# One-hot construction for the edge-count windows shared between the Vector and Scalar engines, with separate ready counts and unrolled leading windows

A Trainium2 kernel in raw Bass, reviewed for correctness before it was run.

## The reference

~~~python
import numpy as np
import jax
import jax.numpy as jnp
def _softmax(x, axis=-1):
    return jax.nn.softmax(x, axis=axis)
def _gelu(x):
    return jax.nn.gelu(x, approximate=True)
def _silu(x):
    return jax.nn.silu(x)
def _sigmoid(x):
    return jax.nn.sigmoid(x)
def _layernorm(x, axis=-1, eps=1e-05):
    m = jnp.mean(x, axis=axis, keepdims=True)
    v = jnp.var(x, axis=axis, keepdims=True)
    return (x - m) / jnp.sqrt(v + eps)
def _scatter_add(tgt, idx, src, axis=0):
    return tgt.at[idx].add(src)
def _segment_sum(src, seg, n):
    return jax.ops.segment_sum(src, seg, n)
kernel_name = 'mk_gnn_resnorm_d2_gnn_r16_1235fe'
def setup_inputs(seed: int=0):
    np.random.seed(seed)
    _w = jnp.asarray
    def _rec_inputs():
        import jax
        import jax.numpy as jnp
        _gk = jax.random.key(seed)
        x = -0.0003019 + 1 * jax.random.normal(jax.random.fold_in(_gk, 1), (625, 1024), jnp.float32)
        src = jax.random.randint(jax.random.fold_in(_gk, 2), (20000,), 0, 625, jnp.int32)
        dst = jax.random.randint(jax.random.fold_in(_gk, 3), (20000,), 0, 625, jnp.int32)
        _o = jnp.argsort(dst, stable=True)
        src = src[_o]
        dst = dst[_o]
        edge_type_2 = jax.random.randint(jax.random.fold_in(_gk, 12), (20000,), 0, 2, jnp.int32)
        edge_type_8 = jax.random.randint(jax.random.fold_in(_gk, 13), (20000,), 0, 8, jnp.int32)
        return (x, src, dst, edge_type_2, edge_type_8)
    x, src, dst, edge_type_2, edge_type_8 = _rec_inputs()
    def _L0_gnn_setup():
        import jax, jax.numpy as jnp
        import numpy as np
        D_MODEL = 1024
        D_FF = 286
        NUM_REL = 2
        EPS = 1e-06
        def t5_layer_norm(x, weight):
            var = jnp.mean(jnp.square(x.astype(jnp.float32)), axis=-1, keepdims=True)
            return weight * (x * jax.lax.rsqrt(var + EPS))
        def rgcn_conv(x, edge_index, edge_type, W_rel, W_root, bias):
            N = x.shape[0]
            src, dst = (edge_index[0], edge_index[1])
            h_src = x[src]
            out = x @ W_root + bias
            for r in range(NUM_REL):
                w = (edge_type == r).astype(x.dtype)
                msg = h_src @ W_rel[r] * w[:, None]
                sums = jax.ops.segment_sum(msg, dst, num_segments=N)
                cnt = jax.ops.segment_sum(w, dst, num_segments=N)
                out = out + sums / jnp.maximum(cnt, 1.0)[:, None]
            return out
        key = jax.random.key(seed)
        ks = jax.random.split(key, 8)
        N, E = (1250, 20000)
        hidden_states = jax.random.normal(ks[0], (N, D_MODEL), dtype=jnp.float32)
        edge_index = jax.random.randint(ks[1], (2, E), 0, N, dtype=jnp.int64)
        edge_type = jax.random.randint(ks[2], (E,), 0, NUM_REL, dtype=jnp.int64)
        ln_weight = jnp.ones((D_MODEL,), dtype=jnp.float32)
        W_rel = jax.random.normal(ks[3], (NUM_REL, D_MODEL, D_FF), dtype=jnp.float32) * (1.0 / np.sqrt(D_MODEL))
        W_root = jax.random.normal(ks[4], (D_MODEL, D_FF), dtype=jnp.float32) * (1.0 / np.sqrt(D_MODEL))
        conv_bias = jnp.zeros((D_FF,), dtype=jnp.float32)
        wo_weight = jax.random.normal(ks[5], (D_FF, D_MODEL), dtype=jnp.float32) * (1.0 / np.sqrt(D_FF))
        return {'hidden_states': hidden_states, 'edge_index': edge_index, 'edge_type': edge_type, 'ln_weight': ln_weight, 'W_rel': W_rel, 'W_root': W_root, 'conv_bias': conv_bias, 'wo_weight': wo_weight}
    _L0_gnn_all = _L0_gnn_setup()
    _L0_gnn_in = {k: v for k, v in _L0_gnn_all.items() if k in ('ln_weight', 'W_rel', 'W_root', 'conv_bias', 'wo_weight')}
    del _L0_gnn_all
    def _L1_gnn_setup():
        import jax, jax.numpy as jnp
        import numpy as np
        N, D, R, E = (625, 1024, 8, 5000)
        def _rgcn(x, edge_index, edge_type, weight, root, bias):
            src, dst = (edge_index[0], edge_index[1])
            msgs = x[src]
            out = x @ root + bias
            n = x.shape[0]
            for r in range(weight.shape[0]):
                mask = (edge_type == r).astype(x.dtype)
                sums = jax.ops.segment_sum(msgs * mask[:, None], dst, num_segments=n)
                cnt = jax.ops.segment_sum(mask, dst, num_segments=n)
                mean = sums / jnp.maximum(cnt, 1.0)[:, None]
                out = out + mean @ weight[r]
            return out
        key = jax.random.key(seed)
        ks = jax.random.split(key, 8)
        s = 1.0 / np.sqrt(D)
        x = jax.random.normal(ks[0], (N, D), dtype=jnp.float32)
        edge_index = jax.random.randint(ks[1], (2, E), 0, N, dtype=jnp.int64)
        edge_type = jax.random.randint(ks[2], (E,), 0, R, dtype=jnp.int64)
        weight = jax.random.normal(ks[3], (R, D, D), dtype=jnp.float32) * s
        root = jax.random.normal(ks[4], (D, D), dtype=jnp.float32) * s
        bias = jnp.zeros((D,), dtype=jnp.float32)
        w_gate = jax.random.normal(ks[5], (2 * D, D), dtype=jnp.float32) * (1.0 / np.sqrt(2 * D))
        b_gate = jnp.zeros((D,), dtype=jnp.float32)
        return {'x': x, 'edge_index': edge_index, 'edge_type': edge_type, 'weight': weight, 'root': root, 'bias': bias, 'w_gate': w_gate, 'b_gate': b_gate}
    _L1_gnn_all = _L1_gnn_setup()
    _L1_gnn_in = {k: v for k, v in _L1_gnn_all.items() if k in ('weight', 'root', 'bias', 'w_gate', 'b_gate')}
    del _L1_gnn_all
    return {'x': x, 'src': src, 'dst': dst, 'edge_type_2': edge_type_2, 'edge_type_8': edge_type_8, 'L0_gnn_ln_weight': _L0_gnn_in['ln_weight'], 'L0_gnn_W_rel': _L0_gnn_in['W_rel'], 'L0_gnn_W_root': _L0_gnn_in['W_root'], 'L0_gnn_conv_bias': _L0_gnn_in['conv_bias'], 'L0_gnn_wo_weight': _L0_gnn_in['wo_weight'], 'L1_gnn_weight': _L1_gnn_in['weight'], 'L1_gnn_root': _L1_gnn_in['root'], 'L1_gnn_bias': _L1_gnn_in['bias'], 'L1_gnn_w_gate': _L1_gnn_in['w_gate'], 'L1_gnn_b_gate': _L1_gnn_in['b_gate']}
def reference(x, src, dst, edge_type_2, edge_type_8, L0_gnn_ln_weight, L0_gnn_W_rel, L0_gnn_W_root, L0_gnn_conv_bias, L0_gnn_wo_weight, L1_gnn_weight, L1_gnn_root, L1_gnn_bias, L1_gnn_w_gate, L1_gnn_b_gate):
    import jax
    import jax.numpy as jnp
    def _L0_gnn_ref(hidden_states, edge_index, edge_type, ln_weight, W_rel, W_root, conv_bias, wo_weight):
        import jax, jax.numpy as jnp
        import numpy as np
        D_MODEL = 1024
        D_FF = 286
        NUM_REL = 2
        EPS = 1e-06
        def t5_layer_norm(x, weight):
            var = jnp.mean(jnp.square(x.astype(jnp.float32)), axis=-1, keepdims=True)
            return weight * (x * jax.lax.rsqrt(var + EPS))
        def rgcn_conv(x, edge_index, edge_type, W_rel, W_root, bias):
            N = x.shape[0]
            src, dst = (edge_index[0], edge_index[1])
            h_src = x[src]
            out = x @ W_root + bias
            for r in range(NUM_REL):
                w = (edge_type == r).astype(x.dtype)
                msg = h_src @ W_rel[r] * w[:, None]
                sums = jax.ops.segment_sum(msg, dst, num_segments=N)
                cnt = jax.ops.segment_sum(w, dst, num_segments=N)
                out = out + sums / jnp.maximum(cnt, 1.0)[:, None]
            return out
        norm_x = t5_layer_norm(hidden_states, ln_weight)
        y = jax.nn.elu(rgcn_conv(norm_x, edge_index, edge_type, W_rel, W_root, conv_bias))
        y = y @ wo_weight
        return hidden_states + y
    def _L1_gnn_ref(x, edge_index, edge_type, weight, root, bias, w_gate, b_gate):
        import jax, jax.numpy as jnp
        import numpy as np
        N, D, R, E = (625, 1024, 8, 5000)
        def _rgcn(x, edge_index, edge_type, weight, root, bias):
            src, dst = (edge_index[0], edge_index[1])
            msgs = x[src]
            out = x @ root + bias
            n = x.shape[0]
            for r in range(weight.shape[0]):
                mask = (edge_type == r).astype(x.dtype)
                sums = jax.ops.segment_sum(msgs * mask[:, None], dst, num_segments=n)
                cnt = jax.ops.segment_sum(mask, dst, num_segments=n)
                mean = sums / jnp.maximum(cnt, 1.0)[:, None]
                out = out + mean @ weight[r]
            return out
        u = _rgcn(x, edge_index, edge_type, weight, root, bias)
        z = jnp.concatenate([u, x], axis=1) @ w_gate + b_gate
        h = jnp.tanh(u) * z + x * (1.0 - z)
        return h
    edge_index = jnp.stack([src, dst])
    x = _layernorm(x + _L0_gnn_ref(x, edge_index, edge_type_2, L0_gnn_ln_weight, L0_gnn_W_rel, L0_gnn_W_root, L0_gnn_conv_bias, L0_gnn_wo_weight), axis=-1)
    x = _layernorm(x + _L1_gnn_ref(x, edge_index, edge_type_8, L1_gnn_weight, L1_gnn_root, L1_gnn_bias, L1_gnn_w_gate, L1_gnn_b_gate), axis=-1)
    return x
_drawn_inputs = setup_inputs
def setup_inputs(seed=0):
    import zlib
    import numpy as np
    out = dict(_drawn_inputs(seed))
    spreads = {'L0_gnn_ln_weight': (1.0, 0.2),
     'L0_gnn_conv_bias': (0.0, 0.1),
     'L1_gnn_bias': (0.0, 0.1),
     'L1_gnn_b_gate': (0.0, 0.1)}
    factors = {}
    for name, (base, spread) in spreads.items():
        noise = np.random.default_rng([zlib.crc32(name.encode()), seed]).standard_normal(out[name].shape)
        drawn = base * np.exp(spread * noise) if base else spread * noise
        out[name] = jnp.asarray(drawn.astype(out[name].dtype))
    for name, factor in factors.items():
        out[name] = (out[name] * factor).astype(out[name].dtype)
    return out
~~~

## The kernel before

This version passed the check below.

Parts that the change does not touch are left out, as marked.

~~~python
from contextlib import ExitStack
import concourse.bass as bass
from concourse import mybir
ALU = mybir.AluOpType
ACT = mybir.ActivationFunctionType
AX = mybir.AxisListType
F32 = mybir.dt.float32
F16 = mybir.dt.float16
I32 = mybir.dt.int32
RMAX = bass.bass_isa.ReduceOp.max
P = 128
NODES, D = 625, 1024
NT = -(-NODES // P)
NPAD = NT * P
TAIL = NODES - (NT - 1) * P
DC = D // P
HALF = D // 2
F = 286
FC = -(-F // P)
FPAD = FC * P
R0, R1 = 2, 8
EDGES = 20000
EC = 125
CH = EDGES // EC
CP = CH // 2
WIN = 14
NWIN = -(-NODES // WIN)
WPAD = NPAD - NWIN * WIN
WCOLS = WIN * (R0 + R1)
MEET = 5
PAIRS = 3
RING = 2 * PAIRS
BLOCKS0 = (1, 1, 1, 1)
BLOCKS = (2, 2, 2, 2)
AHEAD = NWIN - sum(BLOCKS0) - (NT - 1) * sum(BLOCKS)
FIRST = AHEAD + BLOCKS0[0] + BLOCKS0[1]
TOP = 13
EXP_MASK = 0x7F800000
EXP_ONE = 1 << 23
EXP_LEAST = 27
X_GAIN = 2.0 ** 9
PROD_GAIN = 2.0 ** -17
EPS_RMS, EPS_LN = 1e-6, 1e-5
U_W0, U_WO, U_ROOT, U_REL = 0, 1, 2, 4
F3 = (1 + R0) * F
FH = F3 // 2
U_GX = U_REL + 2 * R1
U_GU = U_GX + 2
UNITS = U_GU + 2
def build(nc, x_d, src_d, dst_d, t2_d, t8_d, lnw_d, wrel_d, wroot_d, cb_d, wo_d,
          w1_d, root_d, b1_d, wg_d, bg_d, out_d):
    with ExitStack() as ctx:
        def sb(name, shape, dt):
            return ctx.enter_context(nc.sbuf_tensor(name, shape, dt))
        def ps(name, shape, dt):
            return ctx.enter_context(nc.psum_tensor(name, shape, dt))
        def sem(name):
            return ctx.enter_context(nc.semaphore(name))
        x = sb("x", [P, NT, D], F32)
        u_mem = sb("u_mem", [P, NT * D], F32)
        xT = sb("xT", [P, 2, DC, NPAD], F16)
        stage = sb("stage", [P, 2, DC * HALF], F32)
        wsplit = sb("wsplit", [P, 2, 2, DC * HALF], F16)
        p_mem = sb("p_mem", [P, 2 * NT * HALF], F32)
        c_mem = sb("c_mem", [P, R1 * NT * NPAD], F16)
        vec = sb("vec", [P, D], F32)
        convb = sb("convb", [P, F], F32)
        ident = sb("ident", [P, P], F32)
        iota_src = sb("iota_src", [P, NPAD], F16)
        iota_win = sb("iota_win", [P, WCOLS], F16)
        win_base = sb("win_base", [P, NWIN], F32)
        keyT = sb("keyT", [EC, CH, 3], F32)
        ones = sb("ones", [P, 1], F16)
        eps = sb("eps", [P, 3], F32)
        table = sb("table", [1, NWIN, 5], I32)
        most = sb("most", [1, 1], I32)
        rcnt0 = sb("rcnt0", [P, R0, NT], F32)
# ... lines 78 to 99 left out
        u = u_mem[:, :].rearrange("p (t d) -> p t d", t=NT)
        w_cnt = R0 * NT * NPAD // 2
        cnt2 = u_mem[:, 0:w_cnt].bitcast(F16).rearrange("p (r s n) -> p r s n", r=R0, s=NT)
        acc0 = u_mem[:, w_cnt:w_cnt + NT * FPAD].rearrange("p (t f) -> p t f", t=NT)
        cnt8 = c_mem[:, :].rearrange("p (r s n) -> p r s n", r=R1, s=NT)
        us = c_mem[:, 0:2 * NT * D].bitcast(F32).rearrange("p (t d) -> p t d", t=NT)
        uT = c_mem[:, 2 * NT * D:4 * NT * D].rearrange("p (a c n) -> p a c n", a=2, c=DC)
        gate_land = c_mem[:, 4 * NT * D:4 * NT * D + DC * HALF]
        w_src = RING * 2 * NPAD // 2
        src_mem = p_mem[0:EC, 0:w_src].bitcast(F16)
        win_mem = p_mem[0:EC, w_src:w_src + RING * WCOLS].bitcast(F16)
        ring_src = src_mem.rearrange("p (q e n) -> p q e n", q=RING, e=2)
        ring_win = win_mem.rearrange("p (q e n) -> p q e n", q=RING, e=2)
        oh_src = src_mem[:, 0:2 * MEET * NPAD].rearrange("p (b k n) -> p b k n", b=2, k=MEET)
        oh_win = win_mem[:, 0:2 * MEET * WCOLS].rearrange("p (b k n) -> p b k n", b=2, k=MEET)
        st_mem = stage[:, :, :].rearrange("p s w -> p (s w)")
        w_q = NT * R0 * F // 2
        q_part = [st_mem[:, a * w_q:(a + 1) * w_q].bitcast(F16).rearrange("p (s f) -> p s f", s=NT) for a in range(2)]
        root_stage = xT[:, :, :, :].rearrange("p a c n -> p (a c n)")[:, 0:2 * DC * HALF].bitcast(F32)
        w0_land = u_mem[:, w_cnt:w_cnt + DC // 2 * F3 // 2].bitcast(F16).rearrange("p (c f) -> p c f", c=DC // 2)
        wo_at = 2 * DC * HALF - FC * D
        wo_land = st_mem[:, 2 * w_q:2 * w_q + FC * D // 2].bitcast(F16)
        sp_mem = wsplit[:, :, :, :].rearrange("p s a w -> p (s a w)")
        xs = sp_mem[:, 0:2 * NT * D].bitcast(F32).rearrange("p (t d) -> p t d", t=NT)
        yT = p_mem[:, 0:FC * NPAD].bitcast(F16).rearrange("p (a c n) -> p a c n", a=2, c=FC)
        elu_tmp = p_mem[:, FC * NPAD:FC * NPAD + NT * F].rearrange("p (t f) -> p t f", t=NT)
        w_p = NT * HALF
        p_part = [[p_mem[:, s * w_p + a * w_p // 2:s * w_p + (a + 1) * w_p // 2].bitcast(F16).rearrange(
            "p (t f) -> p t f", t=NT) for a in range(2)] for s in range(2)]
        zx = [p_mem[:, s * w_p:(s + 1) * w_p].rearrange("p (t f) -> p t f", t=NT) for s in range(2)]
        e_at = DC * F3
        edges = st_mem[0:CP, e_at:e_at + 4 * 2 * EC].bitcast(I32).rearrange("p (a h e) -> p a h e", a=4, h=2)
        w_ekey, w_wtmp = 3 * 2 * EC, 24 * NWIN
        ekey = u_mem[0:CP, w_cnt:w_cnt + w_ekey].rearrange("p (a h e) -> p a h e", a=3, h=2)
        wtmp = u_mem[0:CP, w_cnt + w_ekey:w_cnt + w_ekey + w_wtmp].rearrange("p (a j) -> p a j", a=24)
# ... lines 135 to 147 left out
        stage_full = [sem(f"stage_full{s}") for s in range(2)]
        wo_tail_loaded = sem("wo_tail_loaded")
        consts_ready = sem("consts_ready")
        pool_steps = sem("pool_steps")
        pool_turns = sem("pool_turns")
        dve_steps = sem("dve_steps")
        keys_ready = sem("keys_ready")
        keys_turned = sem("keys_turned")
        keyT_ready = sem("keyT_ready")
        bounds_ready = sem("bounds_ready")
        bounds_max = sem("bounds_max")
        table_ready = sem("table_ready")
        onehot_free = sem("onehot_free")
        onehot_ready = sem("onehot_ready")
        chunk_ready = sem("chunk_ready")
        win_counted = sem("win_counted")
        counts_padded = sem("counts_padded")
        win_free = sem("win_free")
        deg0_full = sem("deg0_full")
        deg_full = sem("deg_full")
        sumsq_ready = sem("sumsq_ready")
        rms_std_ready = sem("rms_std_ready")
        rstd_ready = sem("rstd_ready")
        xs_ready = sem("xs_ready")
        turned = sem("turned")
        turned_hi = sem("turned_hi")
        turned_split = sem("turned_split")
        w0_loaded = [sem(f"w0_loaded{a}") for a in range(2)]
        w0_sums = sem("w0_sums")
        w0_scaled = sem("w0_scaled")
        w0_hi = sem("w0_hi")
# ... lines 179 to 220 left out
        def unit_weights(i, slot):
            st, hi, lo = flat_weights(i, slot)
            c = FC if i == U_WO else DC
            return [v.rearrange("p (c f) -> p c f", c=c) for v in (st, hi, lo)]
        def flat_weights(i, slot):
            n = DC * F3 if i == U_W0 else FC * D if i == U_WO else DC * HALF
            if i == U_W0:
                return st_mem[:, 0:n], sp_mem[:, 0:n], sp_mem[:, n:2 * n]
            st = st_mem[:, wo_at:wo_at + n] if i == U_WO else root_stage if i == U_ROOT else stage[:, slot, :]
            return st, wsplit[:, slot, 0, 0:n], wsplit[:, slot, 1, 0:n]
        def scale_col(i, slot):
            return i if i <= U_WO else 2 + slot
        def blocks_of(t):
            first = isinstance(t, int) and t == 0
            k = AHEAD if first else AHEAD + sum(BLOCKS0) - sum(BLOCKS)
            for n in BLOCKS0 if first else BLOCKS:
                yield [(t * sum(BLOCKS) + (k + m), (k + m) % 2) for m in range(n)]
                k += n
        def by_twos(engine, j0, j1, window):
            if j1 - j0 > 3:
                with engine.Fori(0, (j1 - j0) // 2) as it:
                    for b in range(2):
                        window(2 * it + (j0 + b), (j0 + b) % 2)
                j0 = j1 - (j1 - j0) % 2
            for j in range(j0, j1):
                window(j, j % 2)
        GATE = [(0, 0), (1, 0), (0, 1), (1, 1)] + [(t, h) for t in range(2, NT) for h in range(2)]
        def gate_turn(n):
            t, h = GATE[n]
            return 2 * t + h
        REL = U_REL
        def slot_load(i):
            return 16 * ((i + 1) // 2)
        @block.sync
        def _(sp):
            for a, v in enumerate((src_d, dst_d, t8_d, t2_d)):
                sp.dma_start(edges[:, a, :, :], v.rearrange("(h p e) -> p h e", p=CP, e=EC)).then_inc(edges_loaded, 16)
            sp.dma_start(lnw[:, :], lnw_d.rearrange("(c p) -> c p", p=P)).then_inc(lnw_loaded, 16)
            sp.dma_start(x[:, 0:NT - 1, :], x_d[0:(NT - 1) * P, :].rearrange("(t p) d -> p t d", p=P)).then_inc(x_loaded, 16)
            sp.wait_ge(x_padded, 1)
# ... lines 261 to 291 left out
            for t in range(NT):
                n = P if t < NT - 1 else TAIL
                sp.wait_ge(out_ready, t + 1)
                sp.dma_start(out_d[t * P:t * P + n, :], x[0:n, t, :]).then_inc(out_stored, 16)
            sp.wait_ge(out_stored, 16 * NT)
        @block.gpsimd
        def _(pool):
# ... lines 299 to 303 left out
            loose = dict(channel_multiplier=0, allow_small_or_imprecise_dtypes=True)
            nc.gpsimd.iota(win_base[:, :], pattern=[[16 * WIN, NWIN]], base=0, **loose).then_inc(consts_ready, 1)
            nc.gpsimd.iota(ctmp[:, 0, :], pattern=[[-CP, 2]], base=200, channel_multiplier=-1,
                           allow_small_or_imprecise_dtypes=True).then_inc(consts_ready, 1)
            nc.gpsimd.iota(ctmp[:, 1, :], pattern=[[CP, 2]], base=1, channel_multiplier=1,
                           allow_small_or_imprecise_dtypes=True).then_inc(consts_ready, 1)
            nc.gpsimd.iota(iota_src[:, :], pattern=[[1, NPAD]], base=0, **loose).then_inc(consts_ready, 1)
            nc.gpsimd.iota(iota_win[:, 0:WIN * R1].rearrange("p (w r) -> p w r", r=R1), pattern=[[16, WIN], [1, R1]],
                           base=0, **loose).then_inc(consts_ready, 1)
# ... lines 313 to 318 left out
            nc.gpsimd.memset(wtmp[:, 22, :], 1.0).then_inc(consts_ready, 1)
            nc.gpsimd.memset(cnt8[:, :, :, NPAD - WPAD:NPAD], 0.0).then_inc(counts_padded, 1)
            nc.gpsimd.memset(cnt2[:, :, :, NPAD - WPAD:NPAD], 0.0).then_inc(counts_padded, 1)
            pool.wait_ge(bounds_ready, 1)
            nc.gpsimd.partition_all_reduce(wtmp[:, 10:12, :].rearrange("p a j -> p (a j)"),
# ... lines 324 to 338 left out
        def _(act):
# ... lines 340 to 343 left out
            act.wait_ge(consts_ready, 12)
            nc.scalar.activation(std[:, 0, :], ss[:, :], ACT.Sqrt, bias=eps[:, 0:1], scale=1.0 / D).then_inc(rms_std_ready, 1)
            def split_hi(k, t, dst, gain):
                if k == 1:
                    act.wait_ge(wlo_ready, U_ROOT)
                for g in range(2):
                    n = 2 * NT * k + 2 * t + g
                    act.wait_ge(turned, n + 1)
                    nc.scalar.activation(dst[:, 0, 4 * g:4 * g + 4, t * P:(t + 1) * P],
                                         psA[:, g, :].rearrange("p (c n) -> p c n", c=4),
                                         ACT.Copy, scale=gain).then_inc(turned_hi, 1)
            def slot_used(i, j):
                if j <= U_ROOT + 1 and j != REL:
                    act.wait_ge(w_used, 2 if j == U_ROOT + 1 else 1)
                else:
                    act.wait_ge(p_full, NT * (i - (U_ROOT + 1)))
            def weight_sum(i, slot, loads, shape_of=None):
                j = shape_of if shape_of is not None else i
                st, land, _ = flat_weights(j, slot)
                act.wait_ge(stage_full[slot], loads)
                if j == U_WO:
                    land = wo_land
                elif j == U_GU + 1:
                    land = gate_land
                else:
                    slot_used(i, j)
                nc.scalar.activation(land, st, ACT.Abs, accum_out=am[:, slot:slot + 1]).then_inc(wsum_ready, 1)
            def weight_hi(i, slot, shape_of=None):
                j = shape_of if shape_of is not None else i
                st, hi, _ = flat_weights(j, slot)
                act.wait_ge(scale_step, 4 * i + 4)
                if j in (U_WO, U_GU + 1):
                    slot_used(i, j)
                nc.scalar.activation(hi, st, ACT.Copy, scale=sc_f[:, scale_col(j, slot), 2:3]).then_inc(whi_ready, 1)
            act.wait_ge(table_ready, 1)
            most_chunks = act.value_load(most[0:1, 0:1], min_val=1, max_val=CH)
            def copy_window(j, b):
                for bank, s0, s1 in ((2 * b, 0, 3), (2 * b + 1, 3, NT)):
                    w = psP[:, bank, 0:(s1 - s0) * WCOLS].rearrange("p (s k) -> p s k", k=WCOLS)
                    w8 = w[:, :, 0:WIN * R1].rearrange("p s (w r) -> p s r w", r=R1)
                    w2 = w[:, :, WIN * R1:WCOLS].rearrange("p s (w r) -> p s r w", r=R0)
                    o8 = cnt8[:, :, s0:s1, bass.ts(j, WIN)].rearrange("p r s w -> p s r w")
                    o2 = cnt2[:, :, s0:s1, bass.ts(j, WIN)].rearrange("p r s w -> p s r w")
                    nc.scalar.activation(o8, w8, ACT.Copy)
                    last = nc.scalar.activation(o2, w2, ACT.Copy)
                last.then_inc(win_free, 1)
            def copy_few(j, b):
                act.wait_ge(win_counted, j + (1 + 2))
                copy_window(j, b)
            def copy_any(j, b):
                after = act.value_load(table[0:1, j, 3:4], min_val=1, max_val=CH * NWIN)
                act.wait_ge(onehot_free, after + RING)
                copy_window(j, b)
            def copy_windows(j0, j1):
                with act.If(most_chunks <= MEET):
                    by_twos(act, j0, j1, copy_few)
                with act.Else():
                    by_twos(act, j0, j1, copy_any)
            def q_high(t, h):
                act.wait_ge(q_full, 2 * t + h + 1)
                src, cols = ((psA[:, 0, F:FH], slice(0, FH - F)), (psA[:, 1, 0:FH], slice(FH - F, F3 - F)))[h]
                nc.scalar.activation(q_part[0][:, t, cols], src, ACT.Copy, scale=PROD_GAIN).then_inc(q_hi, 1)
            st0, hi0, _ = unit_weights(U_W0, 0)
            def w0_sum(a):
                act.wait_ge(lnwT_ready, 1)
                act.wait_ge(w0_loaded[a], 48)
                for c in range(a * DC // 2, (a + 1) * DC // 2):
                    if a:
                        act.wait_ge(w0_sums, c - DC // 2 + 1)
                    nc.scalar.activation(w0_land[:, c % (DC // 2), :], st0[:, c, :], ACT.Abs, scale=lnwT[:, c:c + 1],
                                         accum_out=am0[:, c:c + 1]).then_inc(w0_sums, 1)
            def norm_x(t):
                nc.scalar.activation(xs[:, t, :], x[:, t, :], ACT.Copy, scale=rstd[:, 0, t:t + 1]).then_inc(xs_ready, 1)
            def w0_high(a):
                for c in range(a * DC // 2, (a + 1) * DC // 2):
                    nc.scalar.activation(hi0[:, c, :], st0[:, c, :], ACT.Copy, scale=w0_scale[:, c:c + 1]).then_inc(w0_hi, 1)
            copy_windows(0, 1)
            act.wait_ge(rstd_ready, 1)
# ... lines 422 to 439 left out
            w0_high(0)
            copy_windows(7, AHEAD)
            w0_high(1)
            act.wait_ge(xs_ready, NT)
            def copy_tile(t, copy):
                for n, windows in enumerate(blocks_of(t)):
                    for j, b in windows:
                        copy(j, b)
                    if n % 2:
                        q_high(t, n // 2)
                    if n == 1:
                        nc.scalar.activation(x[:, t, :], x[:, t, :], ACT.Copy, scale=2.0).then_inc(x_doubled, 1)
            def copy_tiles(copy):
                copy_tile(0, copy)
                with act.Fori(1, NT - 1) as t:
                    copy_tile(t, copy)
                act.wait_ge(wo_tail_loaded, 16)
                weight_sum(U_WO, 1, slot_load(U_WO))
                copy_tile(NT - 1, copy)
            with act.If(most_chunks <= MEET):
                copy_tiles(copy_few)
            with act.Else():
                copy_tiles(copy_any)
            weight_hi(U_WO, 1)
            def elu_exponential(t):
                act.wait_ge(agg0_done, R0 * t + R0)
                nc.scalar.activation(elu_tmp[:, t, :], acc0[:, t, 0:F], ACT.Exp, bias=eps[:, 2:3]).then_inc(elu_exp, 1)
            def y_high(t):
                act.wait_ge(y_turned, t + 1)
                nc.scalar.activation(yT[:, 0, :, t * P:(t + 1) * P],
                                     psA[:, t % 2, 0:FPAD].rearrange("p (c n) -> p c n", c=FC), ACT.Copy).then_inc(y_hi, 1)
            for t in range(NT - 1):
                elu_exponential(t)
            y_high(0)
            y_high(1)
            weight_sum(U_ROOT, 0, slot_load(U_ROOT))
# ... lines 476 to 480 left out
            def ln_deviation(k, t):
                act.wait_ge(ln_var[k], t + 1)
                nc.scalar.activation(std[:, 1 + k, t:t + 1], mv[:, k, t, 1:2], ACT.Sqrt, bias=eps[:, 1:2]).then_inc(ln_std[k], 1)
            def x1_apply(t):
                act.wait_ge(ln_factors, 2 * t + 2)
                nc.scalar.activation(x[:, t, :], x[:, t, :], ACT.Identity, bias=shift[:, t:t + 1],
                                     scale=rstd[:, 1, t:t + 1]).then_inc(x1_ready, 1)
            for t in range(NT):
                ln_deviation(0, t)
# ... lines 490 to 496 left out
            def p_high(i, slot, tiles, first=False):
                j = i - U_REL
                for t in tiles:
                    act.wait_ge(p_full, NT * (i - U_ROOT) + t + 1)
                    if t == 0 and not first:
                        act.wait_ge(agg_full, NT * (j - 1))
                    nc.scalar.activation(p_part[slot][0][:, t, :], psP[:, t, :], ACT.Copy, scale=PROD_GAIN).then_inc(p_hi, 1)
            weight_sum(U_REL, 0, slot_load(U_REL), REL)
            weight_hi(U_REL, 0)
# ... lines 506 to 521 left out
            for t in range(NT):
                nc.scalar.activation(us[:, t, :], u[:, t, :], ACT.Copy, scale=rows_f[:, 1, 2, t:t + 1]).then_inc(us_ready, 1)
            split_hi(2, 0, uT, 1.0)
            weight_hi(U_GU, 0)
# ... lines 526 to 540 left out
        def _(pe):
            pe.wait_ge(consts_ready, 1)
            pe.wait_ge(keys_ready, 5)
            for a in range(3):
                for h in range(2):
                    last = nc.tensor.transpose(psC[0:EC, (2 * a + h) * CP:(2 * a + h + 1) * CP], ekey[:, a, h, :], ident[0:CP, 0:CP])
            pe.wait_ge(lnw_loaded, 16)
            last = nc.tensor.transpose(psC[:, 3 * CH:3 * CH + DC], lnw[:, :], ident[0:DC, 0:DC])
            last.then_inc(keys_turned, 1)
            def turn(k, t, src, ready):
                pe.wait_ge(ready, t + 1)
                for g in range(2):
# ... lines 553 to 555 left out
                    for c in range(4):
                        last = nc.tensor.transpose(psA[:, g, c * P:(c + 1) * P],
                                                   src[:, t, (4 * g + c) * P:(4 * g + c + 1) * P], ident[:, :])
                    last.then_inc(turned, 1)
            pe.wait_ge(table_ready, 1)
            most_chunks = pe.value_load(most[0:1, 0:1], min_val=1, max_val=CH)
            def count_chunk(b, src, win, first):
                for s in range(NT):
                    col = (s % 3) * WCOLS
                    last = nc.tensor.matmul(psP[:, 2 * b + s // 3, col:col + WCOLS], src[:, s * P:(s + 1) * P], win,
                                            start=(first and s % 3 == 0), stop=False, skip_group_check=True)
                return last
            def count_pair(b, slot, first):
                count_chunk(b, ring_src[:, slot, 0, :], ring_win[:, slot, 0, :], first)
                return count_chunk(b, ring_src[:, slot, 1, :], ring_win[:, slot, 1, :], False)
            def count_few(j, b):
                pe.wait_ge(win_free, j + 1)
                for k in range(MEET):
                    pe.wait_ge(chunk_ready, MEET * j + (k + 1))
                    last = count_chunk(b, oh_src[:, b, k, :], oh_win[:, b, k, :], k == 0)
                last.then_inc(win_counted, 1)
            def count_any(j, b):
                pairs = pe.value_load(table[0:1, j, 1:2], min_val=PAIRS, max_val=CP)
                before = pe.value_load(table[0:1, j, 2:3], min_val=0, max_val=CP * NWIN)
                pe.wait_ge(win_free, j + 1)
                pe.wait_ge(onehot_ready, before + 1)
                count_pair(b, before % RING, True).then_inc(onehot_free, 1)
                with pe.Fori(1, pairs) as p:
                    pe.wait_ge(onehot_ready, before + p + 1)
                    count_pair(b, (before + p) % RING, False).then_inc(onehot_free, 1)
            def count_windows(j0, j1):
                with pe.If(most_chunks <= MEET):
                    by_twos(pe, j0, j1, count_few)
                with pe.Else():
                    by_twos(pe, j0, j1, count_any)
            def product(out, lhs, i, slot, t, cols, part=None):
                _, hi, lo = unit_weights(i, slot)
                chunks = FC if i == U_WO else DC
                for c in part or range(chunks):
                    for a, w, first in ((0, hi, c == 0), (0, lo, False), (1, hi, False)):
                        last = nc.tensor.matmul(out, lhs[:, a, c, bass.ts(t, P)], w[:, c, cols],
                                                start=first, stop=(c == chunks - 1 and a == 1))
                return last
            def weights_ready(i):
                pe.wait_ge(whi_ready, i)
                pe.wait_ge(wlo_ready, i)
            def count_tile(t, count):
                for n, windows in enumerate(blocks_of(t)):
# ... lines 604 to 609 left out
                    pe.wait_ge(turned_split, 2 * NT)
                    last = product(psA[:, h, 0:FH], xT, U_W0, 0, t, slice(h * FH, (h + 1) * FH),
                                   range(a * DC // 2, (a + 1) * DC // 2))
                    if a:
                        last.then_inc(q_full, 1)
            count_windows(0, 2)
            turn(0, 0, xs, xs_ready)
# ... lines 617 to 621 left out
            turn(0, 4, xs, xs_ready)
            count_windows(5, AHEAD)
            with pe.If(most_chunks <= MEET):
                count_tile(0, count_few)
                with pe.Fori(1, NT) as t:
                    count_tile(t, count_few)
            with pe.Else():
                count_tile(0, count_any)
# ... lines 630 to 632 left out
            def degree(r, counts):
                for t in range(NT):
                    for s in range(NT):
                        last = nc.tensor.matmul(degrees[:, r, t:t + 1], counts[:, s, t * P:(t + 1) * P], ones[:, :],
                                                start=(s == 0), stop=(s == NT - 1))
                return last
            def degrees8(r0, r1):
                for r in range(r0, r1):
                    degree(r, cnt8[:, r, :, :]).then_inc(deg_full, 1)
            pe.wait_ge(win_free, NWIN + 2)
            pe.wait_ge(keyT_ready, 1)
            pe.wait_ge(lnwT_ready, 1)
            pe.wait_ge(counts_padded, 2)
            for r in range(R0):
                last = degree(R1 + r, cnt2[:, r, :, :])
            last.then_inc(deg0_full, 1)
            pe.wait_ge(q_full, 2 * NT)
            pe.sem_inc(w_used, 1)
            pe.wait_ge(q_done, 3 * NT + 3)
            def aggregate0(t):
                for r in range(R0):
# ... lines 654 to 656 left out
                    for s in range(NT):
                        for a in range(2):
                            last = nc.tensor.matmul(psP[:, 2 + n % 3, 0:F], cnt2[:, r, s, t * P:(t + 1) * P],
                                                    q_part[a][:, s, r * F:(r + 1) * F],
                                                    start=(s == 0 and a == 0), stop=(s == NT - 1 and a == 1))
                    last.then_inc(agg0_full, 1)
            def turn_y(t):
                pe.wait_ge(y_ready, t + 1)
                if t >= 2:
                    pe.wait_ge(y_lo, t - 1)
                for c in range(FC):
                    last = nc.tensor.transpose(psA[:, t % 2, c * P:(c + 1) * P], acc0[:, t, c * P:(c + 1) * P], ident[:, :])
                last.then_inc(y_turned, 1)
            def wo_product(t):
                if t == 0:
# ... lines 672 to 723 left out
            def aggregate(j, r, h, first=False):
                pe.wait_ge(p_done, NT * (j + U_REL - U_ROOT + 1))
                for t in range(NT):
                    if not (first and t < 2):
                        pe.wait_ge(agg_done, NT * j + t - 1)
                    for s in range(NT):
                        for a in range(2):
                            last = nc.tensor.matmul(psA[:, (NT * h + t) % 2, :], cnt8[:, r, s, t * P:(t + 1) * P],
                                                    p_part[h][a][:, s, :], start=(s == 0 and a == 0), stop=(s == NT - 1 and a == 1))
                    last.then_inc(agg_full, 1)
            products(U_ROOT + 1, 1)
            pe.wait_ge(turned_split, 4 * NT)
# ... lines 736 to 774 left out
        def _(dve):
# ... lines 776 to 786 left out
            def row_scales(dst, bits, ready=None, least=EXP_LEAST):
# ... lines 788 to 790 left out
                if ready:
                    last().then_inc(ready, 1)
                    dve.wait_ge(ready, 1)
                else:
# ... lines 795 to 813 left out
            dve.wait_ge(keys_turned, 1)
            nc.vector.tensor_copy(keyT[:, :, :].rearrange("p k a -> p a k"),
                                  psC[0:EC, 0:3 * CH].rearrange("p (a k) -> p a k", a=3)).then_inc(keyT_ready, 1)
            nc.vector.tensor_copy(lnwT[:, :], psC[:, 3 * CH:3 * CH + DC]).then_inc(lnwT_ready, 1)
            dve.wait_ge(bounds_max, 1)
            def row(a):
# ... lines 820 to 824 left out
            step(ts(row(15), pairs_i, float(PAIRS), None, ALU.max))
            step(ts(row(16), row(15), -2.0, float(CH), ALU.mult, ALU.add))
            step(nc.vector.tensor_tensor_scan(row(17), row(22), row(15), 0.0, ALU.mult, ALU.add))
            step(tt(table[:, :, 0], row(12), row(16), ALU.min))
            step(nc.vector.tensor_copy(table[:, :, 1], row(15)))
            step(tt(table[:, :, 2], row(17), row(15), ALU.subtract))
            step(nc.vector.tensor_copy(table[:, :, 3], row(17)))
            step(ts(table[:, :, 4], row(12), float(CH - MEET), None, ALU.min))
            nc.vector.tensor_reduce(most[:, :], row(13), AX.X, ALU.max).then_inc(table_ready, 1)
            def split_lo(k, t, dst, gain):
# ... lines 835 to 841 left out
            def unit_scale(i, slot, shape_of=None):
                j = shape_of if shape_of is not None else i
                c = scale_col(j, slot)
                dve.wait_ge(max_ready, i + 1)
# ... lines 846 to 849 left out
            def unit_lo(i, slot, shape_of=None):
                j = shape_of if shape_of is not None else i
                st, hi, lo = flat_weights(j, slot)
                dve.wait_ge(whi_ready, i)
# ... lines 854 to 856 left out
            dve.sem_inc(win_free, 2)
            dve.sem_inc(q_done, 3)
            dve.wait_ge(table_ready, 1)
            dve.wait_ge(keyT_ready, 1)
            most_chunks = dve.value_load(most[0:1, 0:1], min_val=1, max_val=CH)
            win8 = iota_win[0:EC, 0:WIN * R1]
            win2 = iota_win[0:EC, WIN * R1:WCOLS]
            def onehot_few(j, b):
                chunk = dve.value_load(table[0:1, j, 4:5], min_val=0, max_val=CH - MEET)
                wb = win_base[0:EC, bass.ts(j, 1)]
                dve.wait_ge(win_counted, j + 1)
                for a, w, cols in ((1, win8, slice(0, WIN * R1)), (2, win2, slice(WIN * R1, WCOLS))):
                    n = w.shape[1]
                    stt(oh_win[:, b, :, cols], w.unsqueeze(1).broadcast_to([EC, MEET, n]), wb,
                        keyT[:, bass.ds(chunk, MEET), a:a + 1].broadcast_to([EC, MEET, n]), ALU.add, ALU.is_equal)
                for k in range(MEET):
                    ts(oh_src[:, b, k, :], iota_src[0:EC, :], keyT[:, chunk + k, 0:1], None,
                       ALU.is_equal).then_inc(chunk_ready, 1)
            def onehot_any(j, b):
                chunk = dve.value_load(table[0:1, j, 0:1], min_val=0, max_val=CH - 2 * PAIRS)
                pairs = dve.value_load(table[0:1, j, 1:2], min_val=PAIRS, max_val=CP)
                before = dve.value_load(table[0:1, j, 2:3], min_val=0, max_val=CP * NWIN)
                with dve.Fori(0, pairs) as p:
                    q = before + p
                    dve.wait_ge(onehot_free, q + 1)
                    slot = q % RING
                    wb = win_base[0:EC, bass.ts(j, 1)]
                    for e in range(2):
                        k = (chunk + 2 * p).with_bounds(min_val=0, max_val=CH - 2) + e
                        ts(ring_src[:, slot, e, :], iota_src[0:EC, :], keyT[:, k, 0:1], None, ALU.is_equal)
                        ts(ring_win[:, slot, e, 0:WIN * R1], win8, wb, keyT[:, k, 1:2], ALU.add, ALU.is_equal)
                        last = ts(ring_win[:, slot, e, WIN * R1:WCOLS], win2, wb, keyT[:, k, 2:3],
                                  ALU.add, ALU.is_equal)
                    last.then_inc(onehot_ready, 1)
            def onehot_windows(j0, j1):
                with dve.If(most_chunks <= MEET):
                    by_twos(dve, j0, j1, onehot_few)
                with dve.Else():
                    by_twos(dve, j0, j1, onehot_any)
            def first_sums(t, h):
                dve.wait_ge(q_hi, 2 * t + (h + 1))
                if h == 0:
                    stt(acc0[:, t, 0:F], psA[:, 0, 0:F], ci[:, 0:1], convb[:, :], ALU.mult, ALU.add).then_inc(q_done, 1)
                src, cols = ((psA[:, 0, F:FH], slice(0, FH - F)), (psA[:, 1, 0:FH], slice(FH - F, F3 - F)))[h]
                stt(q_part[1][:, t, cols], src, PROD_GAIN, q_part[0][:, t, cols], ALU.mult, ALU.subtract).then_inc(q_done, 1)
            st0, hi0, lo0 = unit_weights(U_W0, 0)
            def split_x_lo(*tiles):
                for t in tiles:
                    split_lo(0, t, xT, X_GAIN)
            onehot_windows(0, 2)
            dve.wait_ge(rms_std_ready, 1)
            nc.vector.reciprocal(rstd[:, 0, :], std[:, 0, :]).then_inc(rstd_ready, 1)
# ... lines 909 to 913 left out
            split_x_lo(4)
            onehot_windows(6, AHEAD)
            dve.wait_ge(lnwT_ready, 1)
            dve.wait_ge(max_ready, 1)
# ... lines 918 to 927 left out
            dve.wait_ge(w0_scaled, 1)
            onehot_windows(AHEAD, FIRST - 1)
            def w0_low(a):
                for c in range(a * DC // 2, (a + 1) * DC // 2):
# ... lines 932 to 936 left out
            def onehot_tile(t, onehots, first=False):
                for n, windows in enumerate(blocks_of(t)):
                    if not (first and n < 2):
                        for j, b in windows:
                            onehots(j, b)
                    if n == 0 and not first:
                        first_sums(t - 1, 1)
                    if n == 2:
# ... lines 945 to 1139 left out
_INS = ["x", "src", "dst", "edge_type_2", "edge_type_8", "L0_gnn_ln_weight", "L0_gnn_W_rel", "L0_gnn_W_root",
        "L0_gnn_conv_bias", "L0_gnn_wo_weight", "L1_gnn_weight", "L1_gnn_root", "L1_gnn_bias", "L1_gnn_w_gate",
        "L1_gnn_b_gate"]
def kernel(**inputs):
# ... lines 1144 to 1148 left out
    for name in _INS:
        a = np.ascontiguousarray(inputs[name])
        arrays[f"in_{name}"] = a
        args.append(nc.dram_tensor(f"in_{name}", a.shape, mybir.dt.from_np(a.dtype), kind="ExternalInput").ap())
    out = nc.dram_tensor("out", (NODES, D), F32, kind="ExternalOutput").ap()
# ... lines 1154 to 1157 left out
~~~

## The change

In the common case, where no window spans more than `MEET` chunks, the Vector engine builds all five source one-hots of every window. From window `HELPED` on, the change gives the fifth one-hot to the Scalar engine, which builds it as `Relu(1 - |key - iota|)` in two activations right after copying out the window two earlier. The Tensor engine then waits on `chunk_ready` for the first four chunks and on a new `act_chunk_ready` for the last. Windows before `HELPED` keep the old scheme, and their loops are unrolled so that a window's number tells at build time which scheme applies.

~~~diff
--- before.py
+++ after.py
@@ -32,8 +32,9 @@
 RING = 2 * PAIRS
 BLOCKS0 = (1, 1, 1, 1)
 BLOCKS = (2, 2, 2, 2)
 AHEAD = NWIN - sum(BLOCKS0) - (NT - 1) * sum(BLOCKS)
+HELPED = AHEAD + sum(BLOCKS0)
 FIRST = AHEAD + BLOCKS0[0] + BLOCKS0[1]
 TOP = 13
 EXP_MASK = 0x7F800000
 EXP_ONE = 1 << 23
@@ -111,8 +112,9 @@
         ring_src = src_mem.rearrange("p (q e n) -> p q e n", q=RING, e=2)
         ring_win = win_mem.rearrange("p (q e n) -> p q e n", q=RING, e=2)
         oh_src = src_mem[:, 0:2 * MEET * NPAD].rearrange("p (b k n) -> p b k n", b=2, k=MEET)
         oh_win = win_mem[:, 0:2 * MEET * WCOLS].rearrange("p (b k n) -> p b k n", b=2, k=MEET)
+        act_dist = src_mem[:, 2 * MEET * NPAD:(2 * MEET + 1) * NPAD]
         st_mem = stage[:, :, :].rearrange("p s w -> p (s w)")
         w_q = NT * R0 * F // 2
         q_part = [st_mem[:, a * w_q:(a + 1) * w_q].bitcast(F16).rearrange("p (s f) -> p s f", s=NT) for a in range(2)]
         root_stage = xT[:, :, :, :].rearrange("p a c n -> p (a c n)")[:, 0:2 * DC * HALF].bitcast(F32)
@@ -159,8 +161,10 @@
         table_ready = sem("table_ready")
         onehot_free = sem("onehot_free")
         onehot_ready = sem("onehot_ready")
         chunk_ready = sem("chunk_ready")
+        act_distance = sem("act_distance")
+        act_chunk_ready = sem("act_chunk_ready")
         win_counted = sem("win_counted")
         counts_padded = sem("counts_padded")
         win_free = sem("win_free")
         deg0_full = sem("deg0_full")
@@ -241,8 +245,11 @@
                 with engine.Fori(0, (j1 - j0) // 2) as it:
                     for b in range(2):
                         window(2 * it + (j0 + b), (j0 + b) % 2)
                 j0 = j1 - (j1 - j0) % 2
+            for j in range(j0, j1):
+                window(j, j % 2)
+        def few_windows(j0, j1, window):
             for j in range(j0, j1):
                 window(j, j % 2)
         GATE = [(0, 0), (1, 0), (0, 1), (1, 1)] + [(t, h) for t in range(2, NT) for h in range(2)]
         def gate_turn(n):
@@ -389,8 +396,19 @@
                 last.then_inc(win_free, 1)
             def copy_few(j, b):
                 act.wait_ge(win_counted, j + (1 + 2))
                 copy_window(j, b)
+            def onehot_last(j, b):
+                last = act.value_load(table[0:1, j, 4:5], min_val=0, max_val=CH - MEET) + (MEET - 1)
+                nc.scalar.activation(act_dist, iota_src[0:EC, :], ACT.Abs, scale=-1.0,
+                                     bias=keyT[:, last, 0:1]).then_inc(act_distance, 1)
+                act.wait_ge(act_distance, j - (HELPED - 1))
+                nc.scalar.activation(oh_src[:, b, MEET - 1, :], act_dist, ACT.Relu, scale=-1.0,
+                                     bias=1.0).then_inc(act_chunk_ready, 1)
+            def copy_and_help(j, b):
+                copy_few(j, b)
+                if not isinstance(j, int) or HELPED <= j + 2 < NWIN:
+                    onehot_last(j + 2, b)
             def copy_any(j, b):
                 after = act.value_load(table[0:1, j, 3:4], min_val=1, max_val=CH * NWIN)
                 act.wait_ge(onehot_free, after + RING)
                 copy_window(j, b)
@@ -456,9 +474,9 @@
                 act.wait_ge(wo_tail_loaded, 16)
                 weight_sum(U_WO, 1, slot_load(U_WO))
                 copy_tile(NT - 1, copy)
             with act.If(most_chunks <= MEET):
-                copy_tiles(copy_few)
+                copy_tiles(copy_and_help)
             with act.Else():
                 copy_tiles(copy_any)
             weight_hi(U_WO, 1)
             def elu_exponential(t):
@@ -569,10 +587,16 @@
                 count_chunk(b, ring_src[:, slot, 0, :], ring_win[:, slot, 0, :], first)
                 return count_chunk(b, ring_src[:, slot, 1, :], ring_win[:, slot, 1, :], False)
             def count_few(j, b):
                 pe.wait_ge(win_free, j + 1)
+                helped = not isinstance(j, int) or j >= HELPED
                 for k in range(MEET):
-                    pe.wait_ge(chunk_ready, MEET * j + (k + 1))
+                    if not helped:
+                        pe.wait_ge(chunk_ready, MEET * j + (k + 1))
+                    elif k < MEET - 1:
+                        pe.wait_ge(chunk_ready, (MEET - 1) * j + (HELPED + k + 1))
+                    else:
+                        pe.wait_ge(act_chunk_ready, j - (HELPED - 1))
                     last = count_chunk(b, oh_src[:, b, k, :], oh_win[:, b, k, :], k == 0)
                 last.then_inc(win_counted, 1)
             def count_any(j, b):
                 pairs = pe.value_load(table[0:1, j, 1:2], min_val=PAIRS, max_val=CP)
@@ -584,9 +608,9 @@
                     pe.wait_ge(onehot_ready, before + p + 1)
                     count_pair(b, (before + p) % RING, False).then_inc(onehot_free, 1)
             def count_windows(j0, j1):
                 with pe.If(most_chunks <= MEET):
-                    by_twos(pe, j0, j1, count_few)
+                    few_windows(j0, j1, count_few)
                 with pe.Else():
                     by_twos(pe, j0, j1, count_any)
             def product(out, lhs, i, slot, t, cols, part=None):
                 _, hi, lo = unit_weights(i, slot)
@@ -868,9 +892,10 @@
                 for a, w, cols in ((1, win8, slice(0, WIN * R1)), (2, win2, slice(WIN * R1, WCOLS))):
                     n = w.shape[1]
                     stt(oh_win[:, b, :, cols], w.unsqueeze(1).broadcast_to([EC, MEET, n]), wb,
                         keyT[:, bass.ds(chunk, MEET), a:a + 1].broadcast_to([EC, MEET, n]), ALU.add, ALU.is_equal)
-                for k in range(MEET):
+                helped = not isinstance(j, int) or j >= HELPED
+                for k in range(MEET - helped):
                     ts(oh_src[:, b, k, :], iota_src[0:EC, :], keyT[:, chunk + k, 0:1], None,
                        ALU.is_equal).then_inc(chunk_ready, 1)
             def onehot_any(j, b):
                 chunk = dve.value_load(table[0:1, j, 0:1], min_val=0, max_val=CH - 2 * PAIRS)
@@ -889,9 +914,9 @@
                                   ALU.add, ALU.is_equal)
                     last.then_inc(onehot_ready, 1)
             def onehot_windows(j0, j1):
                 with dve.If(most_chunks <= MEET):
-                    by_twos(dve, j0, j1, onehot_few)
+                    few_windows(j0, j1, onehot_few)
                 with dve.Else():
                     by_twos(dve, j0, j1, onehot_any)
             def first_sums(t, h):
                 dve.wait_ge(q_hi, 2 * t + (h + 1))
~~~

## The check

The check is the build for the chip, then a run in the instruction-level simulator with its race detector on. The run must end, and the outputs must be finite and agree with the reference within bounds. The ways it can end:

A. it passes
B. a data race: two accesses to the same memory (SBUF, PSUM or DRAM) that nothing orders, a PSUM bank conflict among them
C. a semaphore race: a wait that different increments can meet, or an increment or clear that is not ordered with a wait and can change what the wait sees
D. deadlock or hang: instructions wait on each other for ever, whether the build finds the cycle, the simulator stops, or the run times out
E. NaN or inf turns up in an output or on the way
F. wrong values: finite, but they differ from the reference by more than the check allows
G. a read of memory that was never written or still holds another tile's data, or an access out of bounds
H. the build refuses the kernel: no space, an operand or instruction that the hardware rules do not allow, or a check of the builder such as low-precision accumulation
I. the chip stops the program with an error

## The review, before the run

**Constants.** `NWIN` = 45, `AHEAD` = 9, `HELPED` = 13. Tile 0 has windows 9–12 and tiles 1–4 have windows 13–44.

**Who counts as helped.** `not isinstance(j, int) or j >= HELPED` is right only if no loop variable covers a window below 13. `few_windows` unrolls the leading windows on PE and DVE, and tile 0 uses a plain int. PE's `Fori(1, NT)` covers exactly 13–44. ACT keeps `by_twos` only with `copy_few` and `copy_any`, which do not test `j`. DVE's tile loop is not shown, but `blocks_of` needs a literal 0 for tile 0.

**chunk_ready.** Windows 0–12 give 65 increments. Before helped window j the total is 65 + 4(j−13) = 4j + 13. PE waits for `(MEET - 1) * j + (HELPED + k + 1)`, so window 13 begins at 66. DVE is the only producer, and `range(MEET - helped)` gives four chunks.

**act_chunk_ready and act_distance.** `copy_and_help` runs for j = 9–44.
- In tile 0, j+2 is 11–14, and only 13 and 14 pass the test.
- The loop over tiles 1–3 helps 15–38.
- The last tile helps 39–44 and stops at `j + 2 < NWIN`.

Each of the 32 windows is helped once, in order. The wait `j - (HELPED - 1)` is 1 for window 13 and 32 for window 44. ACT is the only producer of both semaphores.

**Slot reuse.** ACT writes `oh_src[:, b, MEET - 1, :]` for window j+2 after `act.wait_ge(win_counted, j + (1 + 2))`. With the offset of two, that means window j's matmuls are finished. The parity of j+2 equals `b`. DVE writes only k = 0–3 there, which is disjoint. The older DVE write of chunk 4 is ordered through `chunk_ready`, PE and `win_counted`. DVE writes `oh_win` before the chunks PE already waits for.

**Deadlock.** PE's window j already needed `win_free` from copy j−2. The help for j directly follows that copy and waits only on ACT's own `act_distance`. The positions of `q_high` and `weight_sum(U_WO)` add no new cycle.

**Inputs on ACT.** `table` is ordered by `table_ready`. `keyT` reaches ACT through DVE's `keyT_ready` wait, `chunk_ready`, PE and `win_counted`. `iota_src` is a setup constant covered by the same chain. The index is at most 155 + 4 = 159 of 160.

**Scratch.** `act_dist` is fp16 columns 6400–7039 of 7680 in `src_mem`, past `oh_src`. While the windows are counted, only the ring of the other branch uses those bytes. `elu_tmp` overlaps it later, but `agg0_done` follows PE's use of the last one-hot.

**Least trusted place.** `act_dist` has one buffer.
- Read after write is closed by `act.wait_ge(act_distance, ...)`. The Trainium skill's VectorE page reports stale reads without such a wait, including of a ScalarE output.
- Write after write is closed by the same wait.
- Write after read is not closed by a semaphore. The next window's Abs overwrites what the previous Relu reads, and the intervening `win_counted` wait concerns an earlier window. It rests on ACT being in order: the skill's TensorE page calls ACT's queue strict FIFO, and four copy activations lie between. A detector that demands a semaphore even here would report a race.

**Numerics.** Differences are integers up to 639, exact in fp16. `Relu(1 - d)` is exactly 1 at d = 0 and 0 for d ≥ 1, the same one-hot as `is_equal`.

**Build.** A dynamic scalar pointer is already used on DVE and `value_load` already on ACT. The register-indexed bias `keyT[:, last, 0:1]` and the float `bias=1.0` on Relu are new forms and a small risk. Abs and Relu are in every table set, by the skill's ScalarE page.

Chances: A 71%, B 16%, C 2%, D 2%, E 1%, F 2%, G 1%, H 4%, I 1%.

Forecast: A

## The result

The version failed with a data race.

~~~text
RaceCondition: Single-core race (core 0)
WRITE(p_mem) without proper synchronization with prior op READ(p_mem) which is Activation instruction #89, but this WRITE is only synchronized with Activation instructions through #88.
Prior Instruction I-502 : ACT Activation wait:S[act_distance]>=1 out=[dt.float16@p_mem_set+5760:[[10240, 125], [1, 640]]] in=[dt.float16@p_mem_set+6400:[[10240, 125], [1, 640]], 1, -1, 0] func=ActivationFunctionType.Relu  update:S[act_chunk_ready]++1
Current Instruction I-525 : ACT Activation out=[dt.float16@p_mem_set+6400:[[10240, 125], [1, 640]]] in=[dt.float16@iota_src_set:[[640, 125], [1, 640]], dt.float32@keyT_set:R[Activation_tmp_523][[480, 125], [1, 1]], -1, 0] func=ActivationFunctionType.Abs  update:S[act_distance]++1
~~~

## The repair

A later version passed the same check. Against the failing version:

~~~diff
--- before.py
+++ after.py
@@ -393,18 +393,20 @@
                     o2 = cnt2[:, :, s0:s1, bass.ts(j, WIN)].rearrange("p r s w -> p s r w")
                     nc.scalar.activation(o8, w8, ACT.Copy)
                     last = nc.scalar.activation(o2, w2, ACT.Copy)
                 last.then_inc(win_free, 1)
             def copy_few(j, b):
                 act.wait_ge(win_counted, j + (1 + 2))
                 copy_window(j, b)
             def onehot_last(j, b):
                 last = act.value_load(table[0:1, j, 4:5], min_val=0, max_val=CH - MEET) + (MEET - 1)
+                if not isinstance(j, int) or j > HELPED:
+                    act.wait_ge(act_chunk_ready, j - HELPED)
                 nc.scalar.activation(act_dist, iota_src[0:EC, :], ACT.Abs, scale=-1.0,
                                      bias=keyT[:, last, 0:1]).then_inc(act_distance, 1)
                 act.wait_ge(act_distance, j - (HELPED - 1))
                 nc.scalar.activation(oh_src[:, b, MEET - 1, :], act_dist, ACT.Relu, scale=-1.0,
                                      bias=1.0).then_inc(act_chunk_ready, 1)
             def copy_and_help(j, b):
                 copy_few(j, b)
                 if not isinstance(j, int) or HELPED <= j + 2 < NWIN:
                     onehot_last(j + 2, b)
~~~

## Why

The fault is a write-after-read on `act_dist`, the single scratch buffer in `onehot_last`. For each helped window the `Abs` writes it, and the `Relu` reads it into `oh_src[:, b, MEET - 1, :]`. The next window's `Abs` then overwrites it, and no wait between them depends on that `Relu` being complete.

The tool's offsets identify the buffers. `act_dist` starts at `2 * MEET * NPAD` = 6400, which is the range read and then written. The `Relu` output at 5760 is (1·5 + 4)·640, which is chunk 4 of slot b = 1.

The windows can be counted too. I-502 carries `wait:S[act_distance]>=1`. With `act.wait_ge(act_distance, j - (HELPED - 1))` and `HELPED` = 13, that is window 13, which is odd and so uses slot 1.

On ACT the order is copy 11, help 13, copy 12, help 14, copy 13. At help 14 there are two candidate sources of ordering:

- **Through PE.** Copy 12 waits for `win_counted` ≥ 15, so PE has counted window 12. PE's window 12 began after `win_free` ≥ 13. Two of those increments come from `dve.sem_inc(win_free, 2)`, and the other eleven come from copies 0–10. This path stops short of ACT's copy of window 11.
- **Through ACT's own semaphore.** The wait before window 13's `Relu` proves that window 13's `Abs` is complete, and nothing later.

The latest ACT instruction proven complete is therefore window 13's `Abs`, and the unproven reader is the instruction after it. This fits the message's "#89" and "only synchronized with Activation instructions through #88".

The wait that would have covered the `Relu` is one window late. PE takes window 13's fifth chunk after `act_chunk_ready` ≥ 1 and then raises `win_counted`. ACT waits for that value only in copy 13, which follows help 14. I-525 must therefore be window 14's `Abs`: any later one would sit behind copy 13, whose wait covers window 13's `Relu`. The same gap exists at every later window, because help j+1 follows copy j−1 while copy j is the first to wait on window j. The tool stopped at the first pair.

The repair adds `act.wait_ge(act_chunk_ready, j - HELPED)` before the `Abs`, under `if not isinstance(j, int) or j > HELPED`. Windows 13 to j−1 make j − 13 `Relu` increments, so the wait means that the preceding `Relu` is complete. At window 14 it is `act_chunk_ready` ≥ 1. The guard exempts only window 13, which has no earlier reader. A loop index never falls below 15, so the symbolic case always waits.

Only ACT increments the semaphore, and each awaited `Relu` comes earlier in ACT's own order, so the wait cannot deadlock. It is a real ordering on the reader's completion increment, so it removes the hazard itself. The condition is only there to spare the first window.

The rest of the change has no part in the failure. The repair leaves `few_windows`, the split `chunk_ready` counts, PE's `act_chunk_ready` wait, the register-indexed bias and `bias=1.0` as they were, and the version passes.

A second scratch buffer alternating by `b` would probably satisfy the detector as well, since copy j−2 proves window j−2's `Relu` complete before help j. That variant was not run. No run shows how often the chip or the simulator would have delivered a wrong value.

## On a chip

Harm on a chip looks unlikely but is not shown either way. By the Trainium skill's "TensorE: Matmul & The Clock Gate", ScalarE's queue is strict FIFO, and the code puts the four copy activations of `copy_window` between the `Relu` and the next `Abs`. The stale results measured on the skill's VectorE page are reads after writes, and nothing shown measures this write-after-read.

## The review in hindsight

The review named the exact hazard, "Write after read is not closed by a semaphore", saw that the `win_counted` wait concerned an earlier window, and gave B 16%, but it forecast A. The wrong step was the weight put on "It rests on ACT being in order". Strict FIFO was judged likely to be enough for a race detector that tracks proven completions, although no line was found that closes the point and the review itself said that a stricter detector would report a race.

The unchanged code pointed to the stricter rule. In `w0_sum`, ACT writes `w0_land[:, c % (DC // 2), :]` again four chunks later and first does `act.wait_ge(w0_sums, c - DC // 2 + 1)` on a semaphore that ACT itself raises. That is the same engine and a reused scratch buffer, a write after a write rather than after a read, at least four activations apart, guarded in a version that passed.

The claim "Write after write is closed by the same wait" was right. It also marks how far that wait reaches: to the `Abs`, one instruction short of its reader.

The counts of `chunk_ready`, `act_chunk_ready` and `act_distance`, the slot parity and the numerics hold up.

## What to carry to other kernels

When a change adds a scratch buffer that one engine writes, reads and rewrites, list all three orderings and find a wait for each. A wait on the writer's semaphore proves the write and says nothing about the read after it. Before relying on same-engine order, look at how the passing code reuses scratch on that engine: if it waits on its own semaphore, expect the new buffer to need such a wait or an explicit drain too, one that covers the reader where a read comes before the rewrite. Where a cross-engine chain might cover the reader, work out with numbers which trip's reader it reaches, because here it arrived one window late.
